# A change to a kernel

A Trainium2 kernel in Tile. Each change is traced through the code before it is run; then its result is given, and at the end why.

## The inputs

The reference program's inputs, by name, type and shape:

~~~text
L0_attn_u: float32 [2, 1024, 128]
L0_attn_W_in: float32 [772, 128]
L0_attn_conv_w: float32 [512, 4]
L0_attn_conv_b: float32 [512]
L0_attn_dt_bias: float32 [4]
L0_attn_A_log: float32 [4]
L0_attn_D: float32 [4]
L0_attn_norm_weight: float32 [256]
L0_attn_W_out: float32 [128, 256]
L0_ffn_w1: float32 [8, 128, 64]
L0_ffn_b1: float32 [8, 64]
L0_ffn_w2: float32 [8, 64, 128]
L0_ffn_b2: float32 [8, 128]
L0_ffn_centroids: float32 [8, 128]
L0_ffn_w_route: float32 [8, 128]
L1_attn_Wq: float32 [128, 128]
L1_attn_Wk: float32 [128, 128]
L1_attn_Wv: float32 [128, 128]
L1_attn_Wb: float32 [128]
L1_attn_ln_g: float32 [128]
L1_attn_ln_b: float32 [128]
L1_ffn_router_w: float32 [8, 128]
L1_ffn_experts_bias: float32 [8]
L1_ffn_w1: float32 [8, 128, 256]
L1_ffn_w3: float32 [8, 128, 256]
L1_ffn_w2: float32 [8, 256, 128]
L1_ffn_sw1: float32 [1, 128, 256]
L1_ffn_sw3: float32 [1, 128, 256]
L1_ffn_sw2: float32 [1, 256, 128]
L2_attn_ln_g: float32 [128]
L2_attn_ln_b: float32 [128]
L2_attn_w_qkv: float32 [128, 384]
L2_attn_b_qkv: float32 [384]
L2_attn_w_gate: float32 [128, 128]
L2_attn_b_gate: float32 [128]
L2_attn_w_proj: float32 [128, 128]
L2_attn_b_proj: float32 [128]
L2_ffn_norm1_w: float32 [128]
L2_ffn_Wq: float32 [128, 128]
L2_ffn_Wk: float32 [128, 32]
L2_ffn_Wv: float32 [128, 32]
L2_ffn_Wo: float32 [128, 128]
L2_ffn_norm2_w: float32 [128]
L2_ffn_router_w: float32 [128, 8]
L2_ffn_router_b: float32 [8]
L2_ffn_W1: float32 [8, 128, 512]
L2_ffn_b1: float32 [8, 512]
L2_ffn_W2: float32 [8, 128, 512]
L2_ffn_b2: float32 [8, 512]
L2_ffn_W3: float32 [8, 512, 128]
L2_ffn_b3: float32 [8, 128]
L3_attn_norm_w: float32 [128]
L3_attn_op_w: float32 [128, 128]
L3_attn_op_b: float32 [128]
L3_attn_f_in_w: float32 [514, 64]
L3_attn_f_conv_w: float32 [384, 4]
L3_attn_f_conv_b: float32 [384]
L3_attn_f_dt_bias: float32 [2]
L3_attn_f_A_log: float32 [2]
L3_attn_f_D: float32 [2]
L3_attn_f_gnorm_w: float32 [128]
L3_attn_f_outp_w: float32 [64, 128]
L3_attn_b_in_w: float32 [514, 64]
L3_attn_b_conv_w: float32 [384, 4]
L3_attn_b_conv_b: float32 [384]
L3_attn_b_dt_bias: float32 [2]
L3_attn_b_A_log: float32 [2]
L3_attn_b_D: float32 [2]
L3_attn_b_gnorm_w: float32 [128]
L3_attn_b_outp_w: float32 [64, 128]
L3_ffn_router_w: float32 [16, 128]
L3_ffn_router_bias: float32 [16]
L3_ffn_up_proj: float32 [16, 128, 64]
L3_ffn_gate_proj: float32 [16, 128, 64]
L3_ffn_down_proj: float32 [16, 64, 128]
L3_ffn_sh_gate: float32 [128, 128]
L3_ffn_sh_up: float32 [128, 128]
L3_ffn_sh_down: float32 [128, 128]
~~~

## The kernel

This version passes the check below. Parts that the changes do not touch are left out, as marked.

~~~python
from contextlib import ExitStack
from itertools import chain
import numpy as np
import concourse.bacc as bacc
import concourse.bass as bass
import concourse.tile as tile
from concourse import mybir
from concourse.bass_utils import run_bass_kernel_spmd
F32 = mybir.dt.float32
F32R = mybir.dt.float32r
I32 = mybir.dt.int32
AF = mybir.ActivationFunctionType
ALU = mybir.AluOpType
AX = mybir.AxisListType
PSUM = bass.MemoryType.PSUM
DRAM = bass.MemoryType.DRAM
P = 128
NB, SEQ = 2, 1024
T = NB * SEQ
NT = T // P
TPB = SEQ // P
G = 4
NG = NT // G
LATE = [b * NG // NB + n for n in range(NG // NB) for b in range(NB)]
# ... lines 25 to 29 left out
    def __init__(self):
        self.parts, self.at, self.n = [], {}, 0
    def add(self, name, a):
        a = np.asarray(a)
        rows, dims = a.shape[0], a.shape[1:]
        flat = np.zeros((P, int(np.prod(dims))), np.float32)
        flat[:rows] = a.reshape(rows, -1)
        self.at[name] = (rows, self.n, dims)
# ... lines 38 to 40 left out
        return np.ascontiguousarray(np.concatenate(self.parts, axis=1))
class View:
    def __init__(self, t, pack):
        self.t, self.at = t, pack.at
    def __getitem__(self, name):
        rows, off, dims = self.at[name]
# ... lines 47 to 99 left out
    copy = np.arange(32) // 8
# ... lines 101 to 113 left out
        same = row // (2 * b) == col // (2 * b)
# ... lines 115 to 154 left out
    wq = np.asarray(i["L2_ffn_Wq"]).reshape(P, 4, 4, 1, 8).transpose(0, 2, 1, 3, 4)
    k.add("wq", np.repeat(wq, 4, axis=3).reshape(P, 4, P))
    wk = np.asarray(i["L2_ffn_Wk"]).reshape(P, 4, 1, 8)
# ... lines 158 to 165 left out
    parts = [
        a("W1"),
        a("W2"),
        a("W3").reshape(8, 4, P, P).transpose(0, 2, 1, 3).reshape(8, P, 512),
        a("b1").reshape(8, 4, P).transpose(0, 2, 1),
        a("b2").reshape(8, 4, P).transpose(0, 2, 1),
        np.broadcast_to(a("b3")[:, None, :], (8, P, P)),
    ]
    return np.concatenate(parts, axis=2)
# ... lines 175 to 199 left out
    nw = np.asarray(i["L3_attn_norm_w"])
# ... lines 201 to 214 left out
class Kern:
    def __init__(self, tc, c):
        self.tc, self.nc, self.c = tc, tc.nc, c
        self.turn = 0
        self.table, self.users, self.ahead = None, [], None
    def phase(self, name):
        table = self.nc.scalar.preload_act_table_set(name)
        for op in self.users or [self.table] * (self.table is not None):
            self.behind(table, op)
        self.table, self.users = table, []
    def act(self, out, in_, func, **kw):
        op = self.nc.scalar.activation(out, in_, func, **kw)
        if self.table is not None:
            self.behind(op, self.table)
        self.users.append(op)
        return op
# ... lines 231 to 236 left out
        w, a = (pool.tile(shape, F32, name="nw" + n, tag="nw" + n + str(shape[-1]), bufs=2) for n in "wa")
        yield lambda: nc.vector.tensor_scalar(w, in_, 0.5 * mul, 0.5 * eps, ALU.mult, ALU.add)
        yield from self.newton_rounds(out, w, a)
    def newton_rounds(self, out, w, a):
        nc = self.nc
        yield lambda: nc.vector.tensor_scalar(out.bitcast(I32), w.bitcast(I32), -0.5, 1593268703.0, ALU.mult, ALU.add)
        for _ in range(3):
            yield lambda: nc.vector.tensor_mul(a, out, out)
            yield lambda: nc.vector.scalar_tensor_tensor(a, a, -1.0, w, ALU.mult, ALU.mult)
            yield lambda: nc.vector.scalar_tensor_tensor(out, a, 1.5, out, ALU.add, ALU.mult)
    def copy(self, out, in_):
        self.turn += 1
        if self.turn % 2:
            self.nc.scalar.copy(out, in_)
        else:
            self.nc.vector.tensor_copy(out, in_)
    def mm(self, out, lhsT, rhs, start=True, stop=True):
        op = self.nc.tensor.matmul(out, lhsT=lhsT, rhs=rhs, start=start, stop=stop)
        if self.ahead is not None:
            self.behind(op, self.ahead)
        self.latest = op
    def to_feature_major(self, ps, src, dst, g):
        pt = ps.tile([P, G, P], F32, name="tp", tag="ps")
        for j in range(G):
            self.nc.tensor.transpose(pt[:, j, :], src(g * G + j), self.c["ident"])
        self.copy(dst[:, g * G * P : (g + 1) * G * P], pt.rearrange("p a b -> p (a b)"))
    def rsqrt(self, out, in_, mul, eps):
        nc = self.nc
        nc.vector.tensor_scalar(out, in_, mul, eps, ALU.mult, ALU.add)
        self.act(out, out, AF.Sqrt)
        nc.vector.reciprocal(out, out)
    def powers(self, out, in_, mul, eps):
        self.nc.vector.tensor_scalar(out, in_, mul, eps, ALU.mult, ALU.add)
        self.act(out, out, AF.Ln)
# ... lines 271 to 278 stand in the diff
            nc.vector.bn_aggr(mv[:, j, :], st)
        if newton:
            self.newton(pool, rs, mv[:, :, 1], 1.0, eps)
        else:
            self.rsqrt(rs, mv[:, :, 1], 1.0, eps)
        return mv, rs
    def mean_squares(self, out, mv, rs):
        self.nc.vector.tensor_mul(out, mv[:, :, 1], rs)
        self.nc.vector.tensor_mul(out, out, rs)
    def normalise(self, pool, ps, x, xn, xT, xs=None, ms=None):
        for g in range(NG):
            mv, rs = self.moments(pool, lambda j: x[:, g * G + j, :], G, 1e-5, "ln")
            if ms is not None:
                self.mean_squares(ms[:, g * G : (g + 1) * G], mv, rs)
            for j in range(G):
                i = g * G + j
                self.nc.vector.tensor_scalar(xn[:, i, :], x[:, i, :], mv[:, j, 0:1], rs[:, j : j + 1], ALU.subtract, ALU.mult)
            if xs is not None:
                keep_rows(self, xs, xn, g)
            self.to_feature_major(ps, lambda i: xn[:, i, :], xT, g)
# ... lines 299 to 302 left out
        before, e, after = self.softplus_parts(pool, out, x, shape)
# ... lines 304 to 308 left out
    def softplus_parts(self, pool, out, x, shape):
# ... lines 310 to 312 left out
        before = [lambda: v.scalar_tensor_tensor(e, x, -1.0, x, ALU.mult, ALU.min)]
        after = [
            lambda: v.tensor_scalar_add(s, e, 2.0),
            lambda: v.reciprocal(s, s),
            lambda: v.tensor_mul(s, s, e),
            lambda: v.tensor_mul(s2, s, s),
            lambda: v.tensor_scalar_mul(q, s2, 1.0 / 17.0),
# ... lines 320 to 325 left out
    def top2(self, pool, lg, E, both=None):
        nc = self.nc
        n_tiles = lg.shape[1]
        big = [P, n_tiles, E]
# ... lines 330 to 349 left out
    def lead(self, pool, m1, m2, first):
        d = pool.tile([P, NT], F32, name="rd", tag="rd")
        self.behind(self.nc.vector.tensor_sub(d, m2, m1), first)
        return d
    def pair_softmax(self, pool, d):
        nc = self.nc
        w = pool.tile([P, NT], F32, name="rw", tag="rw")
        self.act(d, d, AF.Exp)
        nc.vector.tensor_scalar_add(w, d, 1.0)
        nc.vector.reciprocal(w, w)
        nc.vector.tensor_mul(d, d, w)
        return w, d
# ... lines 362 to 371 left out
        lg = pool.tile([P, NT, E], F32, name="lg", tag="lg")
# ... lines 373 to 376 left out
class StateSpace:
    def __init__(self, K, pool, ps, parts):
        self.K, self.pool, self.ps, self.parts = K, pool, ps, parts
        for k, m in enumerate(parts):
            m["state"], m["halo"], m["front"], m["decay"], m["key"] = {}, {}, {}, {}, k
    def steps(self, dt):
        K, pool, ps, parts = self.K, self.pool, self.ps, self.parts
# ... lines 384 to 390 left out
        flat = lambda a: a.rearrange("p a b -> p (a b)")
        for k, m in enumerate(parts):
            nc.vector.tensor_add(dtr[:, k], pdt[:, :, k * H : k * H + H], m["dt_bias"].unsqueeze(1).to_broadcast([P, NT, H]))
        every = lambda a: a.rearrange("p n a b -> p (n a b)")
# ... lines 395 to 409 left out
        K, pool, parts = self.K, self.pool, self.parts
# ... lines 411 to 418 left out
        K, v, parts = self.K, self.K.nc.vector, self.parts
        H, n = parts[0]["H"], len(parts)
        at = slice(b * TPB, (b + 1) * TPB)
        flat = lambda a: a[:, :, at, :].rearrange("p n a b -> p n (a b)")
        pdt = tmp.tile([P, TPB, n * H], F32, name="pdt", bufs=2)
        before = [lambda: v.tensor_mul(pdt, raw, scale.unsqueeze(2).to_broadcast([P, TPB, n * H]))]
        for k, m in enumerate(parts):
            before.append(lambda k=k, m=m: v.tensor_add(self.raw[:, k, at], pdt[:, :, k * H : k * H + H], m["dt_bias"].unsqueeze(1).to_broadcast([P, TPB, H])))
        first, e, after = K.softplus_parts(tmp, flat(self.dt), flat(self.raw), [P, n, TPB * H])
        for k, m in enumerate(parts):
            after.append(lambda k=k, m=m: v.scalar_tensor_tensor(self.dA[:, k, at], self.dt[:, k, at], -1.0, m["rate"].unsqueeze(1).to_broadcast([P, TPB, H]), ALU.mult, ALU.mult))
        return before + first, e, after
    def totals(self, b):
        K, parts, n = self.K, self.parts, len(self.parts)
        H = parts[0]["H"]
        at = slice(b * TPB, (b + 1) * TPB)
# ... lines 435 to 441 left out
    def stacked(self, units):
        K, ps = self.K, self.ps
        nc = K.nc
        W = G * P
# ... lines 446 to 471 left out
    def front(self, units, busy=False):
        nc, K, ps = self.K.nc, self.K, self.ps
        pool = nc.vector if busy else nc.gpsimd
        W = G * P
# ... lines 476 to 480 left out
            xr, xs, sz = tile("xr", [P, nx + 2, W + 3]), tile("xs", [P, nx + 2, W], 4), tile("sz", [P, nx, W], 4)
# ... lines 482 to 501 left out
        for (m, b, n), (_, xr, _, _, _) in zip(units, made):
# ... lines 503 to 516 left out
    def decay(self, m, b, n, home, bufs, busy=False):
        K, ps = self.K, self.ps
# ... lines 519 to 525 left out
        bank = lambda name, shape=[P, W]: ps.tile(shape, F32, name=name, tag="ps")
# ... lines 527 to 546 left out
    def unit(self, m, b, n, busy=False):
        K, ps = self.K, self.ps
# ... lines 549 to 554 left out
        four = [P, G, P]
        W = G * P
        tile = lambda name, shape, bufs=2: self.pool.tile(shape, F32, name="u" + name, tag="u" + name, bufs=bufs)
        bank = lambda name, shape=[P, W]: ps.tile(shape, F32, name=name, tag="ps")
# ... lines 559 to 563 left out
        each = lambda a, k: a[:, i0 : i0 + G, 2 * k : 2 * k + 2].unsqueeze(3).to_broadcast([P, G, 2, 64])
# ... lines 565 to 567 left out
                nc.tensor.transpose(pt[:, j, :], tl(xs[:, k, :], j), c["ident"])
            if k < nx:
                nc.vector.tensor_mul(heads(xdt[:, k]), heads(pt), each(m["dt"], k))
                pool.tensor_mul(heads(xst[:, k]), heads(xdt[:, k]), each(m["rest"], k))
# ... lines 572 to 631 left out
        po = bank("pyo", four)
# ... lines 633 to 638 left out
    live = list(parts)
    while live:
        live = [p for p in live if next(p, p) is not p]
def run(*parts):
    live = [iter(p) for p in parts]
    while live:
        for p in list(live):
            part = next(p, None)
            if part is None:
                live.remove(p)
            else:
                part()
def grp(a, g):
    return a[:, g * G : (g + 1) * G, :]
def layer0(K, x, xn, xT, w, e):
    nc, tc, c = K.nc, K.tc, K.c
    with ExitStack() as es:
        pa = es.enter_context(tc.tile_pool(name="a0", bufs=1))
        pf = es.enter_context(tc.tile_pool(name="f0", bufs=1))
        sa = es.enter_context(tc.tile_pool(name="sa0", bufs=5, space=PSUM))
        sf = es.enter_context(tc.tile_pool(name="sf0", bufs=3, space=PSUM))
        K.phase("sqrt_and_others")
        ms = pf.tile([P, NT], F32, name="ms")
# ... lines 662 to 687 left out
        space = StateSpace(K, pa, sa, [m])
# ... lines 689 to 697 left out
        big = [P, NT, 8]
        lg = pf.tile(big, F32, name="lg")
        nc.vector.tensor_mul(lg, pl[:, :, :8], rn.unsqueeze(2).to_broadcast(big))
        nc.vector.tensor_add(lg, lg, pl[:, :, 8:16])
        m1, m2, _ = K.top2(pf, lg, 8)
        keep = pf.tile(big, F32, name="keep")
# ... lines 704 to 719 left out
        high = pf.tile([32, P], F32R, name="b2h")
        nc.scalar.copy(high, e["b2"])
        nc.vector.scalar_tensor_tensor(b2, high.bitcast(F32), e["blow"], e["b2"], ALU.mult, ALU.add)
        acc = {}
        def experts(g):
# ... lines 725 to 731 left out
            for k in range(4):
                ph = sf.tile([P, 512], F32, name="ph", tag="ps")
                K.mm(ph, e["w1"][:, k * P : (k + 1) * P], xT[:, g * 512 : (g + 1) * 512])
                hT.append(pf.tile([P, 512], F32, name="hT", bufs=6))
# ... lines 736 to 739 left out
            po = sf.tile([P, G, P], F32, name="po", tag="ps")
# ... lines 741 to 746 left out
        for n in range(TPB // G):
            if n:
                K.phase("exp_and_others")
                together(*(space.decay(m, b, n, pa, 2) for b in range(NB)))
                K.phase("gelu_and_others")
            together(*(space.unit(m, b, n) for b in range(NB)))
            for g in LATE[n * NB : n * NB + NB]:
                experts(g)
        K.phase("silu_and_others")
        for g in LATE:
            K.act(acc[g], acc[g], AF.Silu)
# ... lines 758 to 778 stand in the diff
            for n in range(n0, min(n0 + 2, d.n)):
                d.load(loaded[n0][:, n - n0, :], n)
        def block(n0):
            if n0 == 0:
                load_rows(0)
# ... lines 784 to 786 left out
            pair = range(n0, min(n0 + 2, d.n))
# ... lines 788 to 795 left out
                nc.tensor.transpose(pt[:, r, :], xb[:, r, :], c["ident"])
# ... lines 797 to 799 left out
            put = sf.tile([P, 2, 2, P], F32, name="pub", tag="ps")[:, :m]
# ... lines 801 to 805 left out
            sg = pf.tile([P, 2, 2, P], F32, name="sgb", bufs=2)[:, :m]
            nc.scalar.activation(sg, pgt, AF.Silu)
            nc.vector.tensor_mul(hb, sg, put)
            po = sf.tile([P, 2, P], F32, name="pob", tag="ps")[:, :m, :]
            for r in range(m):
                for k in range(2):
                    K.mm(po[:, r, :], hb[:, r, k, :], tw[r][:, 512 + k * P : 512 + (k + 1) * P], k == 0, k == 1)
            yb = pf.tile([P, 2, P], F32, name="yb", bufs=4)[:, :m, :]
            K.copy(yb, po)
# ... lines 815 to 822 stand in the diff
        def shared(g):
            rhs = xT[:, g * 512 : (g + 1) * 512]
            hT = pe.tile([P, 2, 512], F32, name="hT")
            for k in range(2):
                pgt = sf.tile([P, 512], F32, name="pgt", tag="ps")
                put = sf.tile([P, 512], F32, name="put", tag="ps")
                K.mm(pgt, t13[:, 0, k * P : (k + 1) * P], rhs)
# ... lines 830 to 843 stand in the diff
            flat = lambda a: a.rearrange("p a b -> p (a b)")
            kr, vb, kb = tmp("kr"), tmp("vb"), tmp("kb")
            beta = pg.tile([P, G], F32, name="beta", bufs=2)
            kk = pg.tile([P, G], F32, name="kk", bufs=2)
            for j in range(G):
                i = g * G + j
                pk = sa.tile([P, 257], F32, name="pk", tag="ps")
# ... lines 851 to 865 left out
            pq = sa.tile([P, 512], F32, name="pq", tag="ps")
            K.mm(pq, w["wq"], xT[:, g * 512 : (g + 1) * 512])
            nc.scalar.mul(flat(grp(qT, g)), pq, float(P) ** -0.5)
            kT, kbT = tmp("kT"), tmp("kbT")
# ... lines 870 to 872 left out
                    nc.tensor.transpose(pt[:, j, :], src[:, j, :], c["ident"])
# ... lines 874 to 892 left out
                    nc.vector.tensor_sub(TTn, c["ident"].unsqueeze(1).to_broadcast(four), Lm)
                    pt = sa.tile(four, F32, name="pT0", tag="ps")
                    for j in range(G):
                        nc.tensor.transpose(pt[:, j, :], TTn[:, j, :], c["ident"])
# ... lines 897 to 954 left out
        def close(g):
            mv, rs = K.moments(pg, lambda j: o[:, g * G + j, :], G, 1e-5, "lo", True)
            for j in range(G):
                i = g * G + j
                nc.vector.tensor_scalar(o[:, i, :], o[:, i, :], mv[:, j, 0:1], rs[:, j : j + 1], ALU.subtract, ALU.mult)
            nc.gpsimd.tensor_mul(grp(o, g), grp(o, g), w["g"].unsqueeze(1).to_broadcast(four))
            nc.gpsimd.tensor_add(grp(o, g), grp(o, g), w["b"].unsqueeze(1).to_broadcast(four))
# ... lines 962 to 966 left out
        together(*(delta(g, b) for b, g in enumerate(LATE[NB:])))
        for g in LATE[:NB]:
            close(g)
        for t in range(G, TPB):
# ... lines 971 to 996 stand in the diff
                K.sumsq(keep, rs[:, i : i + 1], h[:, i, :])
            at = slice(gs[0] * G, gs[-1] * G + G)
            K.powers(rs[:, at], rs[:, at], 1.0 / P, 1e-6)
            for g in gs:
                normed[g] = keep.tile(four, F32, name="hn", bufs=2)
                for j in range(G):
                    i = g * G + j
                    nc.vector.scalar_tensor_tensor(normed[g][:, j, :], h[:, i, :], rs[:, i : i + 1], w["n2"], ALU.mult, ALU.mult)
                nc.sync.dma_start(inp["lists"][0].rearrange("(i p) d -> p i d", p=P)[:, g * G : (g + 1) * G, :], normed[g])
        def hidden_columns(g, ps, tag):
            pt = ps.tile(four, F32, name="tp", tag=tag)
# ... lines 1008 to 1034 stand in the diff
                    sc = e3.enter_context(tc.tile_pool(name="sc2", bufs=2, space=PSUM))
                    so = e3.enter_context(tc.tile_pool(name="so2", bufs=1, space=PSUM))
                    half = TPB * (TPB + 1) // 2
                    mid = TPB * (TPB + 1) - G * (G + 1) // 2
                    routed = [(half + 6, lambda: norm([0, 1])), (mid + 6, lambda: norm([3]))]
# ... lines 1040 to 1046 stand in the diff
            sa = e2.enter_context(tc.tile_pool(name="sa2", bufs=3, space=PSUM))
            sf = e2.enter_context(tc.tile_pool(name="sf2", bufs=5, space=PSUM))
            norm([2])
            K.table, K.users = None, []
            hidden_columns(2, sf, "ps")
            K.group_logits(sf, "ps", lg, hT, 2, w["wr"], w["br"], 8)
            with tc.tile_pool(name="r2", bufs=1) as pr:
                m1, m2, hot = K.top2(pr, lg, 8)
                d = Dispatch(K, pf, pr, sf, hot, 8, 2 * P, inp["lists"])
                w12 = K.pair_softmax(keep, K.lead(keep, m1, m2, d.last))
# ... lines 1057 to 1069 left out
                t = pf.tile([P, inp["rows"].shape[2]], F32, name="tw", bufs=3)
# ... lines 1071 to 1074 left out
                    nc.tensor.transpose(pt[:, r, :], xb[:, r, :], c["ident"])
# ... lines 1076 to 1080 left out
                    p2 = sf.tile([P, 2, 2 * P], F32, name="p2", tag="ps")
# ... lines 1082 to 1084 left out
                        sg = pf.tile([P, 2 * P], F32, name="sg", bufs=3)
                        nc.scalar.activation(sg, p1[:, k - k0, :], AF.Silu, bias=t[:, 1536 + k : 1537 + k])
                        nc.vector.scalar_tensor_tensor(hh[:, k, :], p2[:, k - k0, :], t[:, 1540 + k : 1541 + k], sg, ALU.add, ALU.mult)
                po = sf.tile([P, 2, P], F32, name="po", tag="ps")
# ... lines 1089 to 1095 left out
        K.table, K.users = None, []
        rows = es.enter_context(tc.tile_pool(name="y2", reuse_waits="tile", bufs=1))
        def gather(g):
            parts = list(d.fetch(rows, h, g, w12))
            parts[-1:] = [lambda last=parts[-1]: (last(), K.act(grp(h, g), grp(h, g), AF.Silu))]
            return parts
        def close(g):
            yield lambda: nc.vector.tensor_mul(grp(h, g), grp(h, g), grp(s, g))
            yield lambda: nc.vector.tensor_add(grp(x, g), grp(x, g), grp(h, g))
        last(gather, close)
class Dispatch:
    def __init__(self, K, keep, pool, ps, chosen, E, R, lists, room=None):
# ... lines 1108 to 1190 left out
    def fetch(self, pool, acc, g, weights, ring=("yt", 4)):
        nc, tc = self.K.nc, self.K.tc
        slots = self.ys.rearrange("(k i p) d -> p k i d", k=2, p=P)
        for k, wk in enumerate(weights):
            y = pool.tile([P, G, P], F32, name="yt", tag=ring[0], bufs=ring[1])
            d = nc.sync.dma_start(y, slots[:, k, g * G : (g + 1) * G, :])
            for q in self.out:
                tc.add_manual_dep(d.ins, q.ins.name, mybir.DependencyInfo(mybir.DependencyClass.Sync, mybir.DependencyReason.DATA), reason="slots of any block")
            for j in range(G):
                i = g * G + j
                yield lambda i=i, row=y[:, j, :], wk=wk: self.K.add_scaled(acc, i, row, wk[:, i : i + 1])
def keep_rows(K, xs, src, g):
    K.nc.sync.dma_start(xs.rearrange("(i p) d -> p i d", p=P)[:, g * G : (g + 1) * G, :], grp(src, g))
def linear_attention(K, pa, sa, xT, r2, w, s, last):
# ... lines 1205 to 1214 left out
    for g in range(NG):
# ... lines 1216 to 1283 left out
        K.copy(aT, pt)
        pp = sa.tile(four, F32, name="pproj", tag="ps")
        for j in range(G):
            K.mm(pp[:, j, :], aT[:, j, :], w["wp"])
        nc.vector.tensor_add(grp(s, g), pp, w["bp"].unsqueeze(1).to_broadcast(four))
        yield
class Attention:
# ... lines 1291 to 1346 stand in the diff
            m = min(512, sb * P - a)
            k = min(4, 1 << (512 // m).bit_length() - 1)
            out += [(a, m, j, k, g, False) for j in range(0, 4, k) for g in range(4)]
        return out
    def maxima(self, sb, shared, sm):
        K, pf, qT, kT = self.K, self.pf, self.qT, self.kT
# ... lines 1353 to 1359 left out
        def bank(a, m, j, k, g, masked):
# ... lines 1361 to 1364 left out
            def scores():
                if not masked:
                    tile.append(sm.tile([P, 512], F32, name="pm", tag="pm"))
                rows = slice(32 * g, 32 * g + 32)
# ... lines 1369 to 1411 left out
    def values(self, sb, tb, prs, so):
        if tb == 0:
            self.po = so.tile([P, 4, P], F32, name="pat", tag="pat")
# ... lines 1415 to 1419 left out
    def close(self, sb, sm):
# ... lines 1421 to 1423 left out
        at = pf.tile([P, P], F32, name="at", bufs=2)
        aT = pf.tile([P, P], F32, name="aT", bufs=2)
        def first():
# ... lines 1427 to 1432 left out
            nc.vector.tensor_mul(at.rearrange("p (g j d) -> p g j d", j=4, d=8), hv[:, :, :, :8], rec.unsqueeze(3).to_broadcast([P, 4, 4, 8]))
        def second():
            pt = sm.tile([P, P], F32, name="patT", tag="pm")
            nc.tensor.transpose(pt, at, c["ident"])
            nc.scalar.copy(aT, pt)
        def third():
            ph = sm.tile([P, P], F32, name="pho", tag="pm")
# ... lines 1440 to 1456 stand in the diff
    plan = []
    for n, (b, sb) in enumerate(tiles):
        plan.append(dict(zip(("masked", "plain", "largest", "turn"), seqs[b].maxima(sb, shared, sm))))
        plan[-1]["due"] = first[n] - (2 if n < 3 else 3)
    later = {}
    for s, part in fill:
# ... lines 1463 to 1478 left out
    def run(parts):
        for t in parts:
            if isinstance(t, dict):
                t["turn"]()
                t["turn"] = None
            else:
                t()
# ... lines 1486 to 1493 left out
    def finish(s):
        for n, p in ready:
            if p["largest"] and (n < 4 or plan[n - 4]["turn"] is None):
                p["largest"]()
                p["largest"] = None
                later.setdefault(max(s + 1, first[n] - 1), []).append(p)
        ready.clear()
    def phase(units):
        for a in range(0, len(units), 3):
            whole(units[a : a + 3])
            rows(units[a : a + 3])
# ... lines 1505 to 1510 left out
    for s, (b, sb, tb) in enumerate(steps):
        A = seqs[b]
# ... lines 1513 to 1530 left out
        def last(A=A, s=s, sb=sb, tb=tb, prs=A.pr):
            A.values(sb, tb, prs, so)
            if tb == sb:
                for n, part in enumerate(A.close(sb, sm)):
                    later.setdefault(s + 3 + n, []).append(part)
# ... lines 1536 to 1538 left out
class Layer3:
    def __init__(self, K, es, x, xn, xT, w, inp):
        self.K, self.x, self.xn, self.xT, self.w, self.inp = K, x, xn, xT, w, inp
        self.es = es
    def front(self, gather, close):
# ... lines 1544 to 1546 left out
        self.pa = pa = es.enter_context(tc.tile_pool(name="a3", reuse_waits="tile", bufs=1, side="right"))
        self.sa = sa = es.enter_context(tc.tile_pool(name="sa3", bufs=4, space=PSUM))
        self.sf = sf = es.enter_context(tc.tile_pool(name="sf3", bufs=3, space=PSUM))
        tmp = es.enter_context(tc.tile_pool(name="t3", reuse_waits="tile", bufs=1, side="right"))
# ... lines 1551 to 1555 left out
        x3 = tc.tile_pool(name="x3", reuse_waits="tile", bufs=1, side="right")
# ... lines 1557 to 1573 left out
        def stats(g):
            b = g * G // TPB
            if b not in mean:
                mean[b] = tmp.tile([P, TPB, 2], F32, name="lnmv", bufs=2)
            for i in range(g * G, g * G + G):
                st = st_of[i] = tmp.tile([P, 6], F32, name="lnst", bufs=8)
                yield lambda st=st, i=i: nc.vector.bn_stats(st, x[:, i, :])
            for i in range(g * G, g * G + G):
                yield lambda st=st_of[i], i=i: nc.vector.bn_aggr(mean[b][:, i - b * TPB, :], st)
        def roots(b):
            var, each = mean[b][:, :, 1], [P, 2, TPB]
            w, a = (tmp.tile(each, F32, name="nw" + n, bufs=2) for n in "wa")
            both, pair = factors[:, :, of(b)], rs[:, of(b)]
            v = nc.vector
            yield lambda: v.tensor_scalar(w[:, 0], var, 0.5, 0.5e-5, ALU.mult, ALU.add)
            yield lambda: v.tensor_scalar(w[:, 1], var, 0.5 * (1.0 + 1e-5), 0.5e-10, ALU.mult, ALU.add)
            yield from K.newton_rounds(both, w, a)
            yield lambda: v.tensor_mul(a[:, 0], w[:, 0], both[:, 0])
            yield lambda: v.scalar_tensor_tensor(pair, a[:, 0], 2.0, pair, ALU.mult, ALU.mult)
        def scaled(g):
            r, b = factors[:, 0], g * G // TPB
            for i in range(g * G, g * G + G):
                yield lambda i=i: nc.vector.tensor_scalar(xn[:, i, :], x[:, i, :], mean[b][:, i - b * TPB, 0:1], r[:, i : i + 1], ALU.subtract, ALU.mult)
# ... lines 1597 to 1602 left out
        def columns(g, xw):
            b, l0 = g * G // TPB, g * G % TPB * P
            pt = sf.tile(four, F32, name="tpx", tag="ps")
            for j in range(G):
                nc.tensor.transpose(pt[:, j, :], xw[:, j, :], c["ident"])
            flat = pt.rearrange("p a b -> p (a b)")
            nc.scalar.copy(X[0][:64, b, l0 + 2 : l0 + 514], flat[:64])
            yield lambda: nc.vector.tensor_copy(X[1][64:, b, l0 : l0 + 512], flat[64:])
            pt = sf.tile(four, F32, name="tp", tag="ps")
            for j in range(G):
                turned[g] = nc.tensor.transpose(pt[:, j, :], xn[:, g * G + j, :], c["ident"])
            nc.scalar.copy(xT[:, g * G * P : (g + 1) * G * P], pt.rearrange("p a b -> p (a b)"))
# ... lines 1615 to 1703 left out
    def rest(self, out):
# ... lines 1705 to 1708 left out
        pf = es.enter_context(tc.tile_pool(name="f3", reuse_waits="tile", bufs=1))
        we = inp["experts"](pf)
        pe = es.enter_context(tc.tile_pool(name="e3", reuse_waits="tile", bufs=1))
# ... lines 1712 to 1764 left out
        def turned(g, ring):
            pt = ring.tile(four, F32, name="pacc", tag="ps")
            for j in range(G):
                i = g * G + j
                nc.tensor.transpose(pt[:, j, :], xT[:, i * P : (i + 1) * P], c["ident"])
            return pt
        def finish(g, by):
            nc.vector.tensor_add(grp(x, g), grp(x, g), grp(s0, g))
            by.dma_start(out[:, g * G : (g + 1) * G, :], grp(x, g))
# ... lines 1774 to 1802 left out
def build(tc, io, packs):
    nc = tc.nc
    with ExitStack() as ctx:
        pool = ctx.enter_context(tc.tile_pool(name="const", bufs=1))
        x = pool.tile([P, NT, P], F32, name="x")
        src = io["x"].rearrange("b (t p) d -> p (b t) d", p=P)
        for g in range(NG):
            nc.sync.dma_start(grp(x, g), src[:, g * G : (g + 1) * G, :])
        xn = pool.tile([P, NT, P], F32, name="xn")
        xT = pool.tile([P, T], F32, name="xT")
# ... lines 1813 to 1817 left out
        dram = ctx.enter_context(tc.tile_pool(name="lists", bufs=1, space=DRAM))
        lists = {n: dram.tile([rows, P], F32, name=n) for n, rows in (("xs", T), ("ys", 2 * T))}
        lists["gt"] = dram.tile([16, T], F32, name="gt")
        views = {}
        with tc.tile_pool(name="const0", bufs=1) as pool0:
            w0 = load(pool0, "l0")
            e0 = load(pool0, "e0")
            layer0(K, x, xn, xT, w0, e0)
        later = ctx.enter_context(tc.tile_pool(name="const3", bufs=1))
        views["l3"] = load(later, "l3")
# ... lines 1828 to 1837 stand in the diff
    packs = {"c": const_pack(), "l0": pack_l0(i), "e0": pack_e0(i), "l1": pack_l1(i), "l2": pack_l2(i), "l3": pack_l3(i), "x3": pack_x3(i), "e3": pack_e3(i)}
    arrays = {n: k.array() for n, k in packs.items()}
    arrays.update(rows1=rows_l1(i), rows2=rows_l2(i))
    arrays["x"] = np.ascontiguousarray(i["L0_attn_u"])
    for n in ("sw1", "sw3", "sw2"):
        arrays[n] = np.ascontiguousarray(i["L1_ffn_" + n])
    nc = bacc.Bacc("TRN2", target_bir_lowering=False, num_devices=1)
    io = {n: nc.dram_tensor(f"in_{n}", a.shape, F32, kind="ExternalInput").ap() for n, a in arrays.items()}
    io["out"] = nc.dram_tensor("out", (NB, SEQ, P), F32, kind="ExternalOutput").ap()
# ... lines 1847 to 1850 left out
~~~

## The check

Each version is built for the chip and then run in the instruction-level simulator with its race detector on. The run must end, and the outputs must be finite and agree with the reference within bounds. A version can fail by a data race, a semaphore race, a deadlock, NaN or inf, wrong values, a read of memory that it has not written, or a refusal by the build. The simulator fills memory that was never written with NaN and refuses most reads of bytes that still belong to an earlier tile. Tile gives a tile its slot at its first write; tiles of one tag take their slots in the order in which the code first writes them, while other ready work may be reordered; a deadlock over slots is found when the kernel is built.

## Change 1, to the kernel above

~~~diff
--- before.py
+++ after.py
@@ -271,8 +271,8 @@
         self.act(out, out, AF.Exp, scale=-0.5)
     def moments(self, pool, src, n, eps, tag, newton=False):
         nc = self.nc
-        mv = pool.tile([P, n, 2], F32, name=tag + "mv", tag=tag + "mv")
-        rs = pool.tile([P, n], F32, name=tag + "rs", tag=tag + "rs")
+        mv = pool.tile([P, n, 2], F32, name=tag + "mv", tag=tag + "mv", bufs=2)
+        rs = pool.tile([P, n], F32, name=tag + "rs", tag=tag + "rs", bufs=2)
         for j in range(n):
             st = pool.tile([P, 6], F32, name=tag + "st", tag=tag + "st", bufs=4)
             nc.vector.bn_stats(st, src(j))
@@ -758,21 +758,22 @@
             nc.vector.tensor_mul(grp(s, g), grp(s, g), acc[g])
             nc.vector.tensor_add(grp(x, g), grp(x, g), grp(s, g))
         K.table, K.users = None, []
-def layer1(K, x, xn, xT, w, inp):
+def layer1(K, x, xn, xT, w, inp, follow):
     nc, tc, c = K.nc, K.tc, K.c
     four = [P, G, P]
-    with ExitStack() as es:
+    with ExitStack() as over, ExitStack() as es:
+        sf = over.enter_context(tc.tile_pool(name="sf1", bufs=4, space=PSUM))
+        pk = over.enter_context(tc.tile_pool(name="w1", bufs=1, side="right"))
         pa = es.enter_context(tc.tile_pool(name="a1", bufs=1))
         pg = es.enter_context(tc.tile_pool(name="g1", bufs=1))
         pf = es.enter_context(tc.tile_pool(name="f1", bufs=1))
         sa = es.enter_context(tc.tile_pool(name="sa1", bufs=4, space=PSUM))
-        sf = es.enter_context(tc.tile_pool(name="sf1", bufs=4, space=PSUM))
         K.normalise(pf, sf, x, xn, xT, inp["lists"][0])
         with tc.tile_pool(name="r1", bufs=1) as pr:
             m1, m2, hot = K.top2(pr, K.logits(pr, sf, xT, w["wr"], w["br"], 8), 8)
-            d = Dispatch(K, pf, pr, sf, hot, 8, P, inp["lists"])
-            w12 = K.pair_softmax(pf, K.lead(pf, m1, m2, d.last))
-        pe = es.enter_context(tc.tile_pool(name="e1", bufs=1))
+            d = Dispatch(K, pk, pr, sf, hot, 8, P, inp["lists"])
+            w12 = K.pair_softmax(pk, K.lead(pk, m1, m2, d.last))
+        pe = over.enter_context(tc.tile_pool(name="e1", bufs=1, side="right"))
         loaded = {}
         def load_rows(n0):
             loaded[n0] = pf.tile([P, 2, P], F32, name="xb", bufs=3)
@@ -815,8 +816,8 @@
             for r, n in enumerate(pair):
                 d.store(yb[:, r, :], n)
         acc = pe.tile([P, NT, P], F32, name="acc")
-        t13 = pf.tile([P, 2, 256], F32, name="t13")
-        t2 = pf.tile([P, 2, P], F32, name="t2")
+        t13 = pe.tile([P, 2, 256], F32, name="t13")
+        t2 = pe.tile([P, 2, P], F32, name="t2")
         nc.sync.dma_start(t13[:, 0, :], inp["sw1"][0])
         nc.sync.dma_start(t13[:, 1, :], inp["sw3"][0])
         nc.sync.dma_start(t2, inp["sw2"][0].rearrange("(k p) m -> p k m", p=P))
@@ -830,14 +831,14 @@
                 K.mm(put, t13[:, 1, k * P : (k + 1) * P], rhs)
                 sg = pe.tile([P, 512], F32, name="sg")
                 nc.scalar.activation(sg, pgt, AF.Silu)
-                nc.vector.tensor_mul(hT[:, k, :], sg, put)
+                yield lambda k=k, sg=sg, put=put: nc.vector.tensor_mul(hT[:, k, :], sg, put)
             po = sf.tile(four, F32, name="po", tag="ps")
             for j in range(G):
                 for k in range(2):
                     K.mm(po[:, j, :], hT[:, k, j * P : (j + 1) * P], t2[:, k, :], k == 0, k == 1)
-            K.copy(grp(acc, g), po)
-        big = lambda n: pa.tile([P, NT, P], F32, name=n)
-        kn, qT, WT, TV, AT = big("kn"), big("qT"), big("WT"), big("TV"), big("AT")
+            nc.scalar.copy(grp(acc, g), po)
+        big = lambda n, pool=pa: pool.tile([P, NT, P], F32, name=n)
+        kn, qT, WT, TV, AT = big("kn"), big("qT"), big("WT", pe), big("TV"), big("AT")
         o = WT
         def delta(g, side):
             tmp = lambda n, bufs=2: pg.tile(four, F32, name=n, tag=n, bufs=bufs)
@@ -971,26 +972,116 @@
             scan(t)
         for g in LATE[NB:]:
             close(g)
-        for g in range(NG):
-            shared(g)
+        es.close()
         K.table, K.users = None, []
-        for g in LATE:
-            run(d.fetch(pe, acc, g, w12))
-            K.act(grp(acc, g), grp(acc, g), AF.Silu)
-            nc.vector.tensor_mul(grp(acc, g), grp(acc, g), grp(o, g))
-            nc.vector.tensor_add(grp(x, g), grp(x, g), grp(acc, g))
-def layer2(K, x, xn, xT, w, inp, last):
-    nc, tc, c = K.nc, K.tc, K.c
-    four = [P, G, P]
-    flat = lambda a: a.rearrange("p a b -> p (a b)")
-    with ExitStack() as es:
-        keep = es.enter_context(tc.tile_pool(name="k2", bufs=1))
-        s = keep.tile([P, NT, P], F32, name="s")
-        h = keep.tile([P, NT, P], F32, name="h")
-        hT = keep.tile([P, T], F32, name="hnT")
-        rs = keep.tile([P, NT], F32, name="rs")
-        lg = keep.tile([P, NT, 8], F32, name="lg")
-        r2 = keep.tile([P, NT], F32, name="r2")
+        def gather(g):
+            parts = list(d.fetch(pe, acc, g, w12))
+            parts[-1:] = [lambda last=parts[-1]: (last(), K.act(grp(acc, g), grp(acc, g), AF.Silu))]
+            return parts
+        def finish(g):
+            yield lambda: nc.vector.tensor_mul(grp(acc, g), grp(acc, g), grp(o, g))
+            yield lambda: nc.vector.tensor_add(grp(x, g), grp(x, g), grp(acc, g))
+        follow(sf, shared, gather, finish)
+class Layer2:
+    def __init__(self, K, es, x, xn, xT, w, inp):
+        self.K, self.es, self.x, self.xn, self.xT, self.w, self.inp = K, es, x, xn, xT, w, inp
+    def front(self, sf, shared, gather, close):
+        K, es, x, xn, xT, w = self.K, self.es, self.x, self.xn, self.xT, self.w
+        nc, tc, c = K.nc, K.tc, K.c
+        four = [P, G, P]
+        v = nc.vector
+        self.keep = keep = es.enter_context(tc.tile_pool(name="k2", reuse_waits="tile", bufs=1))
+        self.s = s = keep.tile([P, NT, P], F32, name="s")
+        self.h = h = keep.tile([P, NT, P], F32, name="h")
+        self.hT = hT = keep.tile([P, T], F32, name="hnT")
+        self.rs = keep.tile([P, NT], F32, name="rs")
+        self.lg = keep.tile([P, NT, 8], F32, name="lg")
+        factors = keep.tile([P, 3, NT], F32, name="ars")
+        self.r2 = factors[:, 2]
+        self.e1 = e1 = es.enter_context(ExitStack())
+        self.pf = pf = e1.enter_context(tc.tile_pool(name="f2", reuse_waits="tile", bufs=1))
+        self.seqs = seqs = [Attention(K, pf, xn, w, h, b) for b in range(NB)]
+        self.shared = constants(K, pf, w)
+        of = lambda b: slice(b * TPB, (b + 1) * TPB)
+        mean, st_of = {}, {}
+        with tc.tile_pool(name="sn2", bufs=4, space=PSUM) as sn, tc.tile_pool(name="p2", reuse_waits="tile", bufs=1) as pp:
+            n1 = w["n1"].rearrange("p (f two) -> p f two", two=2)
+            room = s.rearrange("p a b -> p (a b)").rearrange("p (n t f) -> p n t f", n=4, f=64)
+            turn = {}
+            for n, (name, a) in enumerate((("cos", 0), ("sin", 0), ("cos", 1), ("sin", 1))):
+                turn[name, a] = room[:, n]
+                nc.gpsimd.tensor_mul(turn[name, a], w[name], n1[:, :, a].unsqueeze(1).to_broadcast([P, TPB, 64]))
+            def stats(g):
+                b = g * G // TPB
+                if b not in mean:
+                    mean[b] = pp.tile([P, TPB, 2], F32, name="lnmv", bufs=2)
+                for i in range(g * G, g * G + G):
+                    st = st_of[i] = pp.tile([P, 6], F32, name="lnst", bufs=8)
+                    yield lambda st=st, i=i: v.bn_stats(st, x[:, i, :])
+                for i in range(g * G, g * G + G):
+                    yield lambda st=st_of[i], i=i: v.bn_aggr(mean[b][:, i - b * TPB, :], st)
+            def roots(b):
+                var, each = mean[b][:, :, 1], [P, 3, TPB]
+                q, a = (pp.tile(each, F32, name="nw" + n, bufs=2) for n in "wa")
+                every, pair = factors[:, :, of(b)], factors[:, 1:, of(b)]
+                for n, (by, eps) in enumerate(((1.0, 1e-5), (1.0 + 1e-6, 1e-11), (1.0 + 1e-5, 1e-10))):
+                    yield lambda n=n, by=by, eps=eps: v.tensor_scalar(q[:, n], var, 0.5 * by, 0.5 * eps, ALU.mult, ALU.add)
+                yield from K.newton_rounds(every, q, a)
+                yield lambda: v.tensor_mul(a[:, 0], q[:, 0], factors[:, 0, of(b)])
+                yield lambda: v.scalar_tensor_tensor(pair, a[:, 0].unsqueeze(1).to_broadcast([P, 2, TPB]), 2.0, pair, ALU.mult, ALU.mult)
+            def scaled(g):
+                b = g * G // TPB
+                for i in range(g * G, g * G + G):
+                    yield lambda i=i: v.tensor_scalar(xn[:, i, :], x[:, i, :], mean[b][:, i - b * TPB, 0:1], factors[:, 0, i : i + 1], ALU.subtract, ALU.mult)
+            def turned(g, ring):
+                a = seqs[g * G // TPB]
+                a.columns(ring, a.rotated(pp, g * G % TPB, factors[:, 1], turn), hT, g * G % TPB)
+            def projected(g, ring):
+                return seqs[g * G // TPB].project(pp, ring, hT, g * G % TPB)
+            with tc.manual_schedule(engines={mybir.EngineType.DVE}):
+                run(chain(shared(0), shared(1)))
+                run(gather(0))
+                run(shared(2))
+                run(close(0))
+                run(stats(0))
+                run(gather(1))
+                run(close(1))
+                run(stats(1))
+                run(roots(0))
+                run(scaled(0))
+                run(scaled(1))
+                turned(0, sn)
+                turned(1, sn)
+                run(shared(3))
+                run(gather(2))
+                run(close(2))
+                run(stats(2))
+                run(gather(3))
+                run(close(3))
+                run(stats(3))
+                run(projected(0, sn))
+                run(roots(1))
+                run(scaled(2))
+                run(scaled(3))
+                turned(2, sf)
+                turned(3, sf)
+                run(projected(1, sn))
+                run(projected(2, sf))
+                run(projected(3, sf))
+            K.phase("natural_log_exp_and_others")
+            for rate, log in self.inp["rates"]:
+                K.act(rate, log, AF.Exp)
+            for g in range(NG):
+                pt = (sn, sf)[g % 2].tile(four, F32, name="tp", tag="ps")
+                for j in range(G):
+                    nc.tensor.transpose(pt[:, j, :], xn[:, g * G + j, :], c["ident"])
+                nc.scalar.copy(xT[:, g * G * P : (g + 1) * G * P], pt.rearrange("p a b -> p (a b)"))
+    def rest(self, last):
+        K, es, x, xn, xT, w, inp = self.K, self.es, self.x, self.xn, self.xT, self.w, self.inp
+        keep, s, h, hT, rs, lg, r2 = self.keep, self.s, self.h, self.hT, self.rs, self.lg, self.r2
+        nc, tc, c = K.nc, K.tc, K.c
+        four = [P, G, P]
+        flat = lambda a: a.rearrange("p a b -> p (a b)")
         normed = {}
         def norm(gs):
             for i in range(gs[0] * G, gs[-1] * G + G):
@@ -1008,27 +1099,11 @@
             for j in range(G):
                 nc.tensor.transpose(pt[:, j, :], normed[g][:, j, :], c["ident"])
             K.copy(hT[:, g * G * P : (g + 1) * G * P], flat(pt))
-        with ExitStack() as e1:
-            pf = e1.enter_context(tc.tile_pool(name="f2", bufs=1))
-            K.phase("sqrt_and_others")
-            seqs = [Attention(K, pf, xn, w, h, b) for b in range(NB)]
-            ms = keep.tile([P, NT], F32, name="ms")
-            with tc.tile_pool(name="sn2", bufs=8, space=PSUM) as sn, tc.tile_pool(name="p2", bufs=1) as pp:
-                n1 = w["n1"].rearrange("p (f two) -> p f two", two=2)
-                turn = {}
-                for n, a in (("cos", 0), ("sin", 0), ("cos", 1), ("sin", 1)):
-                    turn[n, a] = pp.tile([P, TPB, 64], F32, name=f"{n}{a}")
-                    nc.gpsimd.tensor_mul(turn[n, a], w[n], n1[:, :, a].unsqueeze(1).to_broadcast([P, TPB, 64]))
-                K.normalise(pp, sn, x, xn, xT, None, ms)
-                K.rsqrt(r2, ms, 1.0, 1e-5)
-                for a in seqs:
-                    a.prepare(pp, sn, ms, turn)
-            for rate, log in inp["rates"]:
-                nc.scalar.activation(rate, log, AF.Exp)
+        with self.e1 as e1:
+            pf, seqs = self.pf, self.seqs
             pl = e1.enter_context(tc.tile_pool(name="l2", bufs=1))
             for a in seqs:
                 a.loop = pl
-            K.phase("natural_log_exp_and_others")
             with tc.manual_schedule(engines={mybir.EngineType.PE}):
                 with ExitStack() as e3:
                     sm = e3.enter_context(tc.tile_pool(name="sm2", bufs=3, space=PSUM))
@@ -1040,7 +1115,7 @@
                     for g, s0 in ((0, half + 9), (1, half + 11), (3, mid + 9)):
                         routed.append((s0, lambda g=g: hidden_columns(g, sm, "pm")))
                         routed.append((s0 + 3, lambda g=g: K.group_logits(sm, "pm", lg, hT, g, w["wr"], w["br"], 8)))
-                    softmax_attention(K, pf, sm, sc, so, seqs, routed)
+                    softmax_attention(K, pf, sm, sc, so, seqs, self.shared, routed)
         with ExitStack() as e2:
             pa = e2.enter_context(tc.tile_pool(name="a2", bufs=1))
             pf = e2.enter_context(tc.tile_pool(name="m2", bufs=1))
@@ -1291,56 +1366,53 @@
     def __init__(self, K, pf, xn, w, h, b):
         self.K, self.pf, self.xn, self.w, self.h, self.b = K, pf, xn, w, h, b
         self.mT, self.ao = {}, {}
-    def parts(self, pp, dst, src, low):
-        high = pp.tile([P, 512], F32R, name="high", tag="high", bufs=2)
-        self.K.nc.scalar.copy(high, src)
-        self.K.nc.vector.scalar_tensor_tensor(dst, high.bitcast(F32), low, src, ALU.mult, ALU.add)
-    def prepare(self, pp, sc, ms, turn):
-        K, pf, xn, w, b = self.K, self.pf, self.xn, self.w, self.b
-        nc, c = K.nc, K.c
+        self.qT = pf.tile([P, 4, SEQ], F32R, name="qT", bufs=2)
+        self.kT = pf.tile([P, SEQ], F32R, name="kT", bufs=2)
+        self.va = va = pf.tile([P, TPB, 4, 32], F32, name="va", bufs=2)
+        K.nc.gpsimd.memset(va, 0.0)
+        K.nc.gpsimd.memset(va[:, :, :, 8], 1.0)
+    def rotated(self, pp, t0, ars, turn):
+        K, xn = self.K, self.xn
+        nc = K.nc
         four = [P, G, P]
-        xrT = pp.tile([P, SEQ], F32, name="xrT", bufs=2)
-        rs = pp.tile([P, TPB], F32, name="ars", bufs=2)
-        for g in range(TPB // G):
-            tiles = range(b * TPB + g * G, b * TPB + g * G + G)
-            gr = rs[:, g * G : (g + 1) * G]
-            K.rsqrt(gr, ms[:, tiles.start : tiles.stop], 1.0, 1e-6)
-            xw = pp.tile(four, F32, name="xw", bufs=2)
-            for j, i in enumerate(tiles):
-                nc.scalar.activation(xw[:, j, :], xn[:, i, :], AF.Copy, scale=gr[:, j : j + 1])
-            pair = xw.rearrange("p t (f two) -> p t f two", two=2)
-            xe, xo = pair[:, :, :, 0], pair[:, :, :, 1]
-            at = slice(g * G, g * G + G)
-            cose, sine, coso, sino = (turn[n, a][:, at, :] for a in range(2) for n in ("cos", "sin"))
-            xr = pp.tile(four, F32, name="xr", bufs=2)
-            t2 = pp.tile([P, G, 64], F32, name="t2", bufs=2)
-            t3 = pp.tile([P, G, 64], F32, name="t3", bufs=2)
-            nc.gpsimd.tensor_mul(xr[:, :, :64], xe, cose)
-            nc.gpsimd.tensor_mul(t2, xo, sino)
-            nc.gpsimd.tensor_sub(xr[:, :, :64], xr[:, :, :64], t2)
-            nc.gpsimd.tensor_mul(xr[:, :, 64:], xe, sine)
-            nc.gpsimd.tensor_mul(t3, xo, coso)
-            nc.gpsimd.tensor_add(xr[:, :, 64:], xr[:, :, 64:], t3)
-            K.to_feature_major(sc, lambda i: xr[:, i % G, :], xrT, g)
-        self.qT = qT = pf.tile([P, 4, SEQ], F32R, name="qT", bufs=2)
-        self.kT = kT = pf.tile([P, SEQ], F32R, name="kT", bufs=2)
-        self.va = va = pf.tile([P, TPB, 4, 32], F32, name="va", bufs=2)
-        nc.gpsimd.memset(va, 0.0)
-        nc.gpsimd.memset(va[:, :, :, 8], 1.0)
-        for g in range(TPB // G):
-            cols = slice(g * 512, (g + 1) * 512)
-            pk = sc.tile([P, 512], F32, name="pk", tag="ps")
-            K.mm(pk, w["wk"], xrT[:, cols])
-            self.parts(pp, kT[:, cols], pk, w["klow"])
-            for j in range(4):
-                pq = sc.tile([P, 512], F32, name="pq", tag="ps")
-                K.mm(pq, w["wq"][:, j, :], xrT[:, cols])
-                self.parts(pp, qT[:, j, cols], pq, w["qlow"])
-            pv = sc.tile([P, G, 32], F32, name="pv", tag="ps")
-            for j in range(G):
-                i = g * G + j
-                K.mm(pv[:, j, :], xrT[:, i * P : (i + 1) * P], w["wv"])
-            nc.vector.tensor_copy(va[:, g * G : (g + 1) * G, :, :8], pv.rearrange("p t (g d) -> p t g d", d=8))
+        xw = pp.tile(four, F32, name="xw", bufs=2)
+        for j in range(G):
+            i = self.b * TPB + t0 + j
+            nc.scalar.activation(xw[:, j, :], xn[:, i, :], AF.Copy, scale=ars[:, i : i + 1])
+        pair = xw.rearrange("p t (f two) -> p t f two", two=2)
+        xe, xo = pair[:, :, :, 0], pair[:, :, :, 1]
+        cose, sine, coso, sino = (turn[n, a][:, t0 : t0 + G, :] for a in range(2) for n in ("cos", "sin"))
+        xr = pp.tile(four, F32, name="xr", bufs=2)
+        t2 = pp.tile([P, G, 64], F32, name="t2", bufs=2)
+        t3 = pp.tile([P, G, 64], F32, name="t3", bufs=2)
+        nc.gpsimd.tensor_mul(xr[:, :, :64], xe, cose)
+        nc.gpsimd.tensor_mul(t2, xo, sino)
+        nc.gpsimd.tensor_sub(xr[:, :, :64], xr[:, :, :64], t2)
+        nc.gpsimd.tensor_mul(xr[:, :, 64:], xe, sine)
+        nc.gpsimd.tensor_mul(t3, xo, coso)
+        nc.gpsimd.tensor_add(xr[:, :, 64:], xr[:, :, 64:], t3)
+        return xr
+    def columns(self, ring, xr, xrT, t0):
+        nc, c = self.K.nc, self.K.c
+        pt = ring.tile([P, G, P], F32, name="tp", tag="ps")
+        for j in range(G):
+            nc.tensor.transpose(pt[:, j, :], xr[:, j, :], c["ident"])
+        at = self.b * SEQ + t0 * P
+        nc.scalar.copy(xrT[:, at : at + 512], pt.rearrange("p a b -> p (a b)"))
+    def project(self, pp, ring, xrT, t0):
+        K, w = self.K, self.w
+        at = self.b * SEQ + t0 * P
+        src, cols = xrT[:, at : at + 512], slice(t0 * P, t0 * P + 512)
+        for dst, by, low in ((self.kT[:, cols], w["wk"], w["klow"]), *((self.qT[:, j, cols], w["wq"][:, j, :], w["qlow"]) for j in range(4))):
+            pq = ring.tile([P, 512], F32, name="pq", tag="ps")
+            K.mm(pq, by, src)
+            high = pp.tile([P, 512], F32R, name="high", tag="high", bufs=2)
+            K.nc.scalar.copy(high, pq)
+            yield lambda dst=dst, high=high, low=low, pq=pq: K.nc.vector.scalar_tensor_tensor(dst, high.bitcast(F32), low, pq, ALU.mult, ALU.add)
+        pv = ring.tile([P, G, 32], F32, name="pv", tag="ps")
+        for j in range(G):
+            K.mm(pv[:, j, :], src[:, j * P : (j + 1) * P], w["wv"])
+        yield lambda: K.nc.vector.tensor_copy(self.va[:, t0 : t0 + G, :, :8], pv.rearrange("p t (g d) -> p t g d", d=8))
     def banks(self, sb):
         out = [(sb * P, P, 0, 4, g, True) for g in range(4)]
         for a in range(0, sb * P, 512):
@@ -1440,17 +1512,21 @@
             K.mm(ph, aT, w["wo"])
             nc.vector.tensor_add(self.h[:, i, :], ph, self.xn[:, i, :])
         return first, second, third
-def softmax_attention(K, pf, sm, sc, so, seqs, fill):
+def constants(K, pf, w):
     nc, c = K.nc, K.c
     four = [P, G, P]
     shared = {n: pf.tile(s, F32R, name=n + "R") for n, s in (("ident", [P, P]), ("ones", [P, P]), ("nge", four), ("nle", four))}
-    nc.vector.tensor_copy(shared["ident"], c["ident"])
-    nc.vector.tensor_copy(shared["ones"], c["ones"])
+    nc.scalar.copy(shared["ident"], c["ident"])
+    nc.scalar.copy(shared["ones"], c["ones"])
     for n in ("nge", "nle"):
-        nc.vector.tensor_copy(shared[n], seqs[0].w[n].unsqueeze(1).to_broadcast(four))
+        nc.scalar.copy(shared[n], w[n].unsqueeze(1).to_broadcast(four))
     shared["mp"] = [pf.tile(four, F32R, name=f"mp{n}") for n in range(4)]
     for t in shared["mp"]:
-        nc.vector.memset(t.bitcast(F32), 0.0)
+        nc.gpsimd.memset(t.bitcast(F32), 0.0)
+    return shared
+def softmax_attention(K, pf, sm, sc, so, seqs, shared, fill):
+    nc, c = K.nc, K.c
+    four = [P, G, P]
     tiles = shared["order"] = [(0, n) for n in range(TPB)] + [(1, n) for n in (*range(G, TPB), *range(G - 1, -1, -1))]
     steps = [(b, sb, tb) for b, sb in tiles for tb in range(sb + 1)]
     first = [steps.index((b, sb, 0)) for b, sb in tiles]
@@ -1828,10 +1904,12 @@
         pair = lists["xs"], lists["ys"]
         with tc.tile_pool(name="const2", bufs=1) as pool0:
             views.update((n, load(pool0, n)) for n in ("l1", "l2"))
-            layer1(K, x, xn, xT, views["l1"], {"rows": io["rows1"], "lists": pair, **{n: io[n] for n in ("sw1", "sw3", "sw2")}})
             rates = {d: later.tile([P, 2], F32, name=d + "rate") for d in "fb"}
             third = Layer3(K, ctx, x, xn, xT, views["l3"], {"rates": rates, "load": lambda pool: load(pool, "x3", nc.sync), "experts": lambda pool: load(pool, "e3", nc.sync), "gates": lists["gt"]})
-            layer2(K, x, xn, xT, views["l2"], {"rows": io["rows2"], "lists": pair, "rates": [(rates[d], views["l3"][d + "A_log"]) for d in "fb"]}, third.front)
+            with ExitStack() as held:
+                second = Layer2(K, held, x, xn, xT, views["l2"], {"rows": io["rows2"], "lists": pair, "rates": [(rates[d], views["l3"][d + "A_log"]) for d in "fb"]})
+                layer1(K, x, xn, xT, views["l1"], {"rows": io["rows1"], "lists": pair, **{n: io[n] for n in ("sw1", "sw3", "sw2")}}, second.front)
+                second.rest(third.front)
         third.rest(io["out"].rearrange("b (t p) d -> p (b t) d", p=P))
 def kernel(**inputs):
     i = {n: np.asarray(a) for n, a in inputs.items()}
~~~

### Trace

1. Hunks in order.
- `moments`: `mv`, `rs` get `bufs=2`.
- `layer1`: `sf1` (PSUM, 4 banks), new `w1` and `e1` move to the outer stack `over`; `w1` and `e1` are `side="right"`; `d` and `w12` live in `pk`.
- `t13`, `t2`, `WT` (= `o`) move to `pe`; `shared` becomes a generator with `nc.scalar.copy` for `acc`.
- `es.close()` frees `a1`, `g1`, `f1`, `sa1`; the tail becomes `gather` and `finish`, passed to `Layer2.front`.
- `Layer2.front`: `k2`, `f2`, `sn2` (4 banks), `p2`; `turn` aliases `s`; `hT` holds the rotated columns; Newton factors; a manual DVE order; `xT` rewritten at the end.
- `rest`: the old prologue is removed.
- `Attention`: `prepare` is split into `rotated`, `columns`, `project`.
- `constants`: copies move to ScalarE, memsets to GpSimd.
- `build`: `Layer2` wraps `layer1` through `held`.

2. PSUM banks. During the body of `layer1`: `sf1` 4 + `sa1` 4 = 8. After `es.close()`: `sf1` 4 + `sn2` 4 = 8. `sf1` was opened first, so `sa1` closes above it. `sn2` closes inside `front` and `sf1` closes when `layer1` returns, so `rest` opens `sm2`, `sc2`, `so2` with all banks free.

3. Pool order. On the left, `f1`, `g1`, `a1` close before `k2`, `f2`, `p2` open above `const2`. On the right, `e1` closes, then `w1`. `k2` and `f2` outlive them but are on the other side. `with self.e1` closes `l2` and `f2`; the later close by `held` finds that stack empty. `Layer3.front` opens its pools on `ctx` while `k2` is open, as the nesting did under the old `es`; its lines are partly left out.

4. Does the tail read anything from a closed pool? `shared` reads `xT`, `t13`, `t2` (`pe`) and `sf`. `fetch` reads `self.ys` (DRAM), `self.out` and `w12` (`pk`). `finish` reads `acc` and `o` (`pe`). All are open until `follow` returns. The tiles `Dispatch` keeps are in `pk`; its body is left out.

5. SBUF per partition in `front`. `x`, `xn`, `xT`: 24 KiB. `k2`: 24 KiB, `hn` 4 KiB, small tiles. `f2`, in the printed lines: `qT` 2×16, `kT` 2×4, `va` 2×4, constants 1+4+8 = 61 KiB, plus `at` and `aT`. `p2`: `xw` 4, `xr` 4, `t2`/`t3` 4, `high` 4 = 16 KiB. `e1`: `acc` 8, `WT` 8, `t13`/`t2` 3, `hT` 4, `sg` 2, `yt` 8 = 33 KiB. That is about 165 KiB, plus the packs `c`, `l1`, `l2`, `l3`, `w1` and any tiles in left-out lines, whose sizes are left out. The total cannot be formed. `turn` (8 KiB) and `xrT` (8 KiB) were folded into `s` and `hT`, which recovers 16 KiB against the 33 KiB of `e1` now alive.

6. `shared` under `run`. `next` traces two matmuls and the Silu for k=0, `run` calls the multiply at once, then k=1 follows. With one slot for `sg`, the k=1 Silu waits for the k=0 multiply, which comes earlier in the DVE order. PSUM tiles per group are `pgt`, `put`, `pgt`, `put`, `po`: the fifth needs a slot in a ring of 4, and the first `pgt` is released by its Silu. The `po` matmuls are traced on the final `next`, after both multiplies. `k == 0` starts each group, and each j group ends before the next begins.

7. Write-before-read of `acc`. `shared(0)`, `shared(1)` precede `gather(0)`; `shared(2)` and `shared(3)` precede `gather(2)` and `gather(3)`. `gather` calls `list(...)`, which traces both `yt` loads before their readers. The ring has 4 slots and takes 2 per group; `gather(2)` reuses slots released by the readers of `gather(0)`, which are earlier on DVE.

8. `xT` and `xn` hazards. `shared(3)` reads layer-1 `xT`, and the rewrite of `xT` is the last loop of `front`, later in program order. `turned(0)` writes `k2`'s `hT`, not `xT`. `scaled(0)` overwrites `xn` after layer 1's readers, including the `keep_rows` store, were traced.

9. Statistics. `g*G//TPB` is 0, 0, 1, 1. `stats(0)` fills `mean[0][:,0:4]` and `stats(1)` fills 4:8 before `roots(0)`; the same holds for b=1. `lnst` has 8 slots for 4 tiles per group, `lnmv` 2 slots for 2 tiles, `nww` and `nwa` 2 each. Each `stats(g)` follows `close(g)`, so it sees the updated `x`.

10. Factors. With e1 = 1e-5, ms = var/(var+e1). The old `ars` is (ms+1e-6)^-0.5 = sqrt(var+e1)/sqrt(var(1+1e-6)+1e-11). Row 1 has `by=1+1e-6`, `eps=1e-11`; row 2 has `1+1e-5` and `1e-10`, matching the old `r2`. `a[:,0] = q0*f0 = 0.5*sqrt(var+e1)`, and the factor 2.0 times `pair` completes it. The seed writes all three rows of `every` before any read. The generator expression `"nw" + n` is consumed at the unpacking. In the final instruction both inputs start at partition 0.

11. `room`. `s` flat is 2048 floats; n=4, f=64 gives t=8=TPB. The order cos0, sin0, cos1, sin1 matches the keys. GpSimd writes each quarter before `rotated` reads it, and all are slices of one tile. `s` is first used for its own purpose in `rest`, after the last `rotated`; the lines of `linear_attention`, which writes it first, are partly left out.

12. Indices. `t0 = g*G % TPB` is 0, 4, 0, 4. `at` = 0, 512, 1024, 1536 into `hT` of width 2048. `cols` = 0:512, 512:1024 per sequence. `i = b*8+t0+j` indexes `factors[:,1]` globally, up to 15. `hidden_columns` overwrites `hT` in `rest`, after every `project`.

13. Deadlock in the manual DVE order? `turned(0)` and `turned(1)` take two `sn` slots, each released by a ScalarE copy. `projected(0)` takes 6 tiles from a ring of 4, each released by its DVE part in order. `high` has 2 slots, freed by DVE parts in trace order. `xw` and `xr` number 2 need the slots of number 0, freed by GpSimd work and transposes that depend only on `scaled(0)` and work traced before it. The last `tp` tiles follow the `project` tiles in write order and need only `scaled`. Every DVE part depends on work traced before it, so no cycle appears.

14. Activation tables. `K.users` holds the four Silu operations from `gather`; `phase` places the table load behind them. The Silu in `shared(3)` is not in the list, but `gather(3)`'s Silu depends on it through `acc`. The rate Exp is now under `natural_log_exp_and_others`, which the Trainium skill, ScalarE: Activation LUTs, lists as holding exp and ln; copy is in every set.

15. Operands. ScalarE writing `F32R` from an F32 source already occurs for `high`; the broadcast source keeps dim 0 as partitions. The GpSimd memsets target SBUF tiles through an F32 view. The two `va` memsets and the later DVE copy touch one tile and are tracked.

16. No printed line leads to a failure. The remaining risks are, first, SBUF space in `front`, where the sum could not be formed, then the reuse of freed `a1`/`g1`/`f1` bytes by `k2` and `f2`. The riskiest new access is the reuse of `hT` for rotated columns; it is closed by `hidden_columns` being traced only in `rest`, after `run(projected(3, sf))`. The forecast is a pass.

Verdict before the run: it passes the check (chance of passing: 66 in 100).

### Result

The version passed the check.

## Why change 1 passed

A near version deadlocked:

~~~text
DeadlockException: Deadlock detected!
Tile yt_4231 (needed by I-4232, InstDMACopy from kernel.py::1271) is waiting for a slot of tag 'yt' (without tag= or offset=, a tile's tag is its name) of pool 'e1' (bufs=4); all of that tag's slots are held by yt_4061, yt_4063, yt_4114, yt_4116.
Tile hT_4019 (needed by I-4026, InstTensorTensor from kernel.py::834) is waiting for a slot of tag 'hT' (without tag= or offset=, a tile's tag is its name) of pool 'e1' (bufs=1); all of that tag's slots are held by hT_4011.
[cut]
~~~

From that version to this one:

~~~diff
--- before.py
+++ after.py
@@ -1040,5 +1040,5 @@
                 return seqs[g * G // TPB].project(pp, ring, hT, g * G % TPB)
             with tc.manual_schedule(engines={mybir.EngineType.DVE}):
-                run(shared(0), shared(1))
+                run(chain(shared(0), shared(1)))
                 run(gather(0))
                 run(shared(2))
~~~

The fragile place is the first line of the manual DVE order, where the generator `shared` runs twice. Its `hT = pe.tile([P, 2, 512], F32, name="hT")` has one slot in `e1`. With `chain`, `shared(0)` is exhausted first: both multiplies into `hT` and the `po` matmuls that read it are traced before `shared(1)` writes its own `hT`.

In the near version, `run(shared(0), shared(1))` takes one part from each in turn. The DVE order becomes multiply (g=0, k=0), (1, 0), (0, 1), (1, 1), and `manual_schedule` likely holds it. The second multiply needs the slot. The message shows hT_4019, needed by I-4026, waiting on hT_4011. Line 834 is that multiply, and both tiles are numbered before the first `yt` tile of `gather(0)`, so they belong to groups 1 and 0. That tile is released only after the `po` matmuls, which need multiply (0, 1), traced behind the blocked one. The cycle closes whatever DVE's order: multiply (0, 1) reads the third `sg` tile, and the single `sg` slot is held by the second until the blocked multiply reads it. The `yt` wait likely follows: four tiles hold the ring and their readers are likely later on DVE.

The rule comes from the check and the message: a slot is taken at first write and freed after the last access. The order of the parts comes from the code of `run`. In the kernel before the change, `shared(g)` ran whole per group, which protected the single slot. The near version built no program; the pass settles nothing about the chip.

The trace in hindsight. The forecast was right. Step 13 decided it: each DVE part depends on earlier-traced work. No step named the single `hT` slot or `chain` as its guard; of the slots, step 6 checked only `sg` and the PSUM ring. Step 5's "constants 1+4+8" recounts as 0.5+0.5, 2+2 and 4×2, 13 KiB in all, and stands, as do 61, 16 and 33. Steps 3, 4, 5, 7 and 11 rested on left-out lines (`Layer3.front`, `Dispatch`, pack sizes, `add_scaled`, `linear_attention`). The result settles SBUF space and the reuse of freed `a1`, `g1`, `f1` bytes, for the build and simulator.

To carry over. When a function becomes a generator run under a fixed engine order, list every one-slot tile that lives across a `yield`. Check that two instances are chained, not interleaved, so the first tile's last reader does not depend on work queued behind the second tile's first write.
